# A change to a kernel

A Trainium2 kernel in raw Bass. Each change is traced through the code before it is run; then its result is given, and at the end why.

## The inputs

From the reference program:

~~~python
kernel_name = 'mk_macaron_d1_jaxref_r4_ead143'
_drawn_inputs = setup_inputs
def setup_inputs(seed: int=0):
    np.random.seed(seed)
    _w = jnp.asarray
    def _L0_attn_setup():
        import jax, jax.numpy as jnp
        import numpy as np
        B, T, D, H = (1, 1024, 256, 16)
        HD = D // H
        W_LOCAL = 64
        N_GLOBAL = 64
        key = jax.random.key(seed)
        ks = jax.random.split(key, 7)
        s = 0.02
        return {'hidden_states': jax.random.normal(ks[0], (B, T, D), dtype=jnp.float32), 'Wqkv': jax.random.normal(ks[1], (D, 3 * D), dtype=jnp.float32) * s, 'bqkv': jnp.zeros((3 * D,), dtype=jnp.float32), 'Wout': jax.random.normal(ks[2], (D, D), dtype=jnp.float32) * s, 'bout': jnp.zeros((D,), dtype=jnp.float32), 'Wg': jax.random.normal(ks[3], (D, 1), dtype=jnp.float32) * s, 'bg': jnp.zeros((1,), dtype=jnp.float32)}
    _L0_attn_in = _L0_attn_setup()
    def _L0_ffn_setup():
        import jax, jax.numpy as jnp
        import numpy as np
        import math
        EMBED_DIM = 256
        FFN_DIM = 1024
        N_EXPERTS = 8
        TOP_K = 2
        CAP_FACTOR = 1.25
        key = jax.random.key(seed)
        k0, k1, k2, k3 = jax.random.split(key, 4)
        B, S = (4, 512)
        x = jax.random.normal(k0, (B, S, EMBED_DIM), dtype=jnp.float32)
        Wr = jax.random.normal(k1, (EMBED_DIM, N_EXPERTS), dtype=jnp.float32) * 0.02
        W1 = jax.random.normal(k2, (N_EXPERTS, EMBED_DIM, FFN_DIM), dtype=jnp.float32) * 0.02
        W2 = jax.random.normal(k3, (N_EXPERTS, FFN_DIM, EMBED_DIM), dtype=jnp.float32) * 0.02
        return {'x': x, 'Wr': Wr, 'W1': W1, 'W2': W2}
    _L0_ffn_in = _L0_ffn_setup()
    _d = {'L0_attn_hidden_states': _L0_attn_in['hidden_states'], 'L0_attn_Wqkv': _L0_attn_in['Wqkv'], 'L0_attn_bqkv': _L0_attn_in['bqkv'], 'L0_attn_Wout': _L0_attn_in['Wout'], 'L0_attn_bout': _L0_attn_in['bout'], 'L0_attn_Wg': _L0_attn_in['Wg'], 'L0_attn_bg': _L0_attn_in['bg'], 'L0_ffn_Wr': _L0_ffn_in['Wr'], 'L0_ffn_W1': _L0_ffn_in['W1'], 'L0_ffn_W2': _L0_ffn_in['W2']}
    _x0 = _d['L0_attn_hidden_states']
    _d['L0_attn_hidden_states'] = jax.random.normal(jax.random.fold_in(jax.random.key(seed), 1), (4, 2048, 256), dtype=_x0.dtype)
    del _x0
    return _d
def setup_inputs(seed=0):
    import zlib
    import numpy as np
    out = dict(_drawn_inputs(seed))
    spreads = {'L0_attn_bqkv': (0.0, 0.1), 'L0_attn_bout': (0.0, 0.1)}
    factors = {'L0_attn_Wqkv': 6.934, 'L0_attn_Wg': 8.0}
    for name, (base, spread) in spreads.items():
        noise = np.random.default_rng([zlib.crc32(name.encode()), seed]).standard_normal(out[name].shape)
        drawn = base * np.exp(spread * noise) if base else spread * noise
        out[name] = jnp.asarray(drawn.astype(out[name].dtype))
    for name, factor in factors.items():
        out[name] = (out[name] * factor).astype(out[name].dtype)
    return out
~~~

## The kernel

This version passes the check below. Parts that the changes do not touch are left out, as marked.

~~~python
import concourse.bass as bass
from concourse import mybir
from contextlib import ExitStack
FP32, FP16, BF16, I32 = mybir.dt.float32, mybir.dt.float16, mybir.dt.bfloat16, mybir.dt.int32
ALU = mybir.AluOpType
ACT = mybir.ActivationFunctionType
AX = mybir.AxisListType
P = 128
BATCH, SEQ, D = 4, 2048, 256
TOK = BATCH * SEQ
HEADS, HD = 16, 16
PAIRS = HEADS // 2
WINDOW = 64
N_GLOBAL = 64
EXPERTS, FFN, TOP_K = 8, 1024, 2
CAP = -(-TOK * TOP_K * 5 // (4 * EXPERTS))
EPS = 1e-5
KD = D // P
KF = FFN // P
GROUP = 4
GTOK = GROUP * P
GROUPS = TOK // GTOK
SLOTS = 256
HALVES = SLOTS // P
TILES = (TOK * TOP_K + EXPERTS * (SLOTS - 1)) // SLOTS
FULL_TILES = TOK * TOP_K // SLOTS
LIST_PAD = EXPERTS * TOK
SEQP = SEQ + 2 * WINDOW
QT = 64
SPAN = 4 * QT
# ... lines 31 to 34 left out
VW = 2 * (HD + 1)
VROW = PAIRS * 2 * VW
WORDS = 4
# ... lines 38 to 43 left out
class Memory:
    semaphores = []
    def __init__(self, nc, ctx, phase):
        self.nc, self.ctx, self.phase = nc, ctx, phase
    def sb(self, name, shape, dt=FP32):
        return self.ctx.enter_context(self.nc.sbuf_tensor(f"{self.phase}_{name}", shape, dt))
    def ps(self, name, shape=(P, 512), dt=FP32):
        return self.ctx.enter_context(self.nc.psum_tensor(f"{self.phase}_{name}", list(shape), dt))
    def sem(self, name):
        s = self.ctx.enter_context(self.nc.semaphore(f"{self.phase}_{name}"))
        self.semaphores.append(s)
        return s
    def lasting_sem(self, name):
        return self.ctx.enter_context(self.nc.semaphore(name))
class Chain:
    def __init__(self, eng, sem, base=0):
        self.eng, self.sem, self.base, self.n = eng, sem, base, 0
    def __call__(self, ins):
        self.n += 1
        ins.then_inc(self.sem, 1)
        self.eng.wait_ge(self.sem, self.base + self.n)
def clear_semaphores(nc):
    with nc.Block() as block:
        @block.gpsimd
        def _(pool):
            for s in Memory.semaphores:
                pool.sem_clear(s)
    Memory.semaphores.clear()
def constants(m):
# ... lines 73 to 76 left out
    c["first"] = m.sb("first", [P, EXPERTS])
    c["base"] = m.sb("base", [P, EXPERTS])
    c["token"] = m.sb("token", [P, GROUP])
    c["power"] = m.sb("power", [P, GROUP])
    c["count"] = m.sb("count", [P, EXPERTS])
    c["start_of"] = m.sb("start_of", [1, TILES], I32)
# ... lines 83 to 88 stand in the diff
            c[name] = [[m.lasting_sem(f"{name}_{b}{h}") for h in range(HALVES)] for b in range(2)]
    c["w1"] = m.sb("w1", [P, EXPERTS, 2, KD * FFN], FP16)
    c["w2"] = m.sb("w2", [P, EXPERTS, 2, KF * D], FP16)
# ... lines 92 to 106 left out
def set_constants(pool, c, const_set):
    link = Chain(pool, const_set)
    link(pool.memset(c["ident"][:, :], 0.0))
    link(pool.affine_select(out=c["ident"][:, :], in_=c["ident"][:, :], compare_op=ALU.not_equal, fill=1.0,
                            base=0, pattern=[[-1, P]], channel_multiplier=1))
    link(pool.memset(c["power"][:, :], -0.5))
    link(pool.iota(c["first"][:, :], pattern=[[-1, EXPERTS]], base=EXPERTS, channel_multiplier=0,
                   allow_small_or_imprecise_dtypes=True))
    link(pool.iota(c["base"][:, :], pattern=[[TOK, EXPERTS]], base=0, channel_multiplier=0,
                   allow_small_or_imprecise_dtypes=True))
    link(pool.memset(c["ident16"][:, :], 0.0))
    link(pool.affine_select(out=c["ident16"][:, :], in_=c["ident16"][:, :], compare_op=ALU.not_equal, fill=1.0,
                            base=0, pattern=[[-1, P]], channel_multiplier=1))
    return link
def set_mask(link, pool, c):
    link(pool.memset(c["mask"][:, :, :], 0.0))
    for half in (0, QT):
        rows = slice(half, half + QT)
        left, right = c["mask"][rows, 0, :], c["mask"][rows, 1, :]
        link(pool.affine_select(out=left, in_=left, compare_op=ALU.is_ge, fill=MASKED,
# ... lines 127 to 136 stand in the diff
    xnT = [m.sb(f"xnT{b}", [P, KD, GTOK]) for b in two]
    wr = m.sb("wr", [P, KD, EXPERTS])
    before = m.sb("before", [P, P], BF16)
# ... lines 140 to 155 left out
    slot = m.sb("slot", [P, 2, GROUP])
# ... lines 157 to 159 left out
    psT = [m.ps(f"psT{k}") for k in range(KD)]
# ... lines 161 to 173 left out
    counts_i = m.sb("counts_i", [1, EXPERTS], I32)
    tiles_of = m.sb("tiles_of", [1, EXPERTS])
    last = m.sb("last", [1, EXPERTS])
# ... lines 177 to 190 left out
        zero32 = zeros[:, 0:2 * D].bitcast(FP32)
        fill_set, list_filled, filled, copied = (
            m.sem("fill_set"), m.sem("list_filled"), m.sem("filled"), m.sem("copied"))
# ... lines 194 to 202 left out
        one_row = m.sb("one_row", [1, P], FP16)
# ... lines 204 to 214 left out
    def exists(g):
        return 0 <= g < GROUPS
    with nc.Block() as block:
        @block.sync
        def _(sp):
# ... lines 220 to 246 left out
            def copy_x(g):
                rows = slice(g * GTOK, (g + 1) * GTOK)
                sp.dma_start(acc_d[rows, :].rearrange("(p j) d -> p (j d)", p=P),
                             x_src[rows, :].rearrange("(p j) d -> p (j d)", p=P)).then_inc(copied, 16)
            def fill_lists(name, done):
# ... lines 252 to 254 left out
                sp.dma_start(scratch[name][LIST_PAD:LIST_PAD + SLOTS, :].rearrange("(p s) e -> p s e", p=1),
                             empty[0:1, :, :]).then_inc(done, 16)
# ... lines 257 to 266 stand in the diff
                for side in (0, SEQP - WINDOW):
                    for r in range(2 * D // P):
                        sp.dma_start(ks[r, :, :, side:side + WINDOW], zk).then_inc(filled, 16)
                        n += 1
                    sp.dma_start(vs[side:side + WINDOW, :, :],
                                 zeros[0:WINDOW, :].rearrange("p (b n) -> p b n", b=BATCH)).then_inc(filled, 16)
                    sp.dma_start(scratch["padk"][0:1, side:side + WINDOW], padk[0:1, 0:WINDOW]).then_inc(filled, 16)
                    n += 2
                sp.dma_start(scratch["padk"][0:1, WINDOW:WINDOW + SEQ].rearrange("a (p s) -> (a p) s", p=16),
                             zeros[0:16, 0:SEQ // 16]).then_inc(filled, 16)
# ... lines 277 to 502 left out
        def _(dve):
# ... lines 504 to 566 left out
                    link(dve.tensor_tensor(key[:, :, :], key[:, :, :], over(c["first"]), ALU.mult))
# ... lines 568 to 600 left out
                    dve.tensor_scalar(entry[b][:, k, :, 0], c["token"][:, :], float(g * GTOK), None, ALU.add)
# ... lines 602 to 604 left out
            def step(g):
# ... lines 606 to 621 left out
                if g == -2:
# ... lines 623 to 625 left out
                    dve.tensor_copy(run[:, :], c["base"][:, :]).then_inc(counted, 1)
# ... lines 627 to 629 left out
            link(dve.tensor_tensor(c["count"][:, :], run[:, :], c["base"][:, :], ALU.subtract))
            count = c["count"][0:1, :]
            link(dve.tensor_reduce(most[:, :], count, AX.X, ALU.max))
            link(dve.tensor_scalar(c["over_cap"][:, :], most[:, :], float(cap), None, ALU.is_gt))
            link(dve.tensor_scalar(counts_i[:, :], count, float(SLOTS - 1), None, ALU.add))
# ... lines 635 to 640 stand in the diff
            for e in range(EXPERTS - 1):
                link(dve.tensor_scalar(past[:, :], tile[:, :], last[:, e:e + 1], None, ALU.is_ge))
                link(dve.tensor_tensor(expert[:, :], expert[:, :], past[:, :], ALU.add))
# ... lines 644 to 655 left out
def capacity_phase(nc, ctx, c, scratch, which, cap=CAP):
    m = Memory(nc, ctx, f"cap{which}")
    over_cap, iotas = c["over_cap"], m.sem("iotas")
    S = TOK * EXPERTS // P
# ... lines 660 to 664 left out
    one_row = m.sb("one_row", [P, S])
    same = m.sb("same", [P, P])
    earlier = m.sb("earlier", [P, P])
    bit = m.sb("bit", [P, 1], I32)
    one_i = m.sb("one_i", [P, 1], I32)
# ... lines 670 to 675 left out
    entries_in, entries_out = m.sem("entries_in"), m.sem("entries_out")
    rows_ready, sums_ready = m.sem("rows_ready"), m.sem("sums_ready")
    search, gates_done = m.sem("search"), m.sem("gates_done")
    pool_links = 8
    lists = scratch[f"list{which}"][0:LIST_PAD, :].rearrange("(p s) e -> p s e", p=P)
# ... lines 681 to 700 stand in the diff
            with dve.If(flag > 0):
                s = Chain(dve, search)
                dve.wait_ge(iotas, pool_links)
                dve.wait_ge(entries_in, 16)
                s(dve.tensor_copy(gates[:, :], entries[:, :, 1].bitcast(FP32)))
                s(dve.memset(floor_i[:, :], 0))
                s(dve.memset(bit[:, :], 1 << (SEARCH_BITS - 1)))
                with dve.Fori(0, SEARCH_BITS) as i:
                    t = Chain(dve, search, 3 + i * SEARCH_LINKS)
                    t(dve.tensor_tensor(guess[:, :], floor_i[:, :], bit[:, :], ALU.bitwise_or))
                    dve.tensor_scalar(above[:, :], gates[:, :], guess[:, :].bitcast(FP32), None, ALU.is_ge, ALU.add,
                                      accum_out=in_row[:, 0:1]).then_inc(rows_ready, 1)
                    dve.wait_ge(sums_ready, i + 1)
                    t(dve.tensor_scalar(enough[:, :], ps[:, 0:1], float(cap), -1.0, ALU.is_ge, ALU.mult))
                    t(dve.tensor_tensor(enough[:, :], enough[:, :], bit[:, :], ALU.bitwise_and))
                    t(dve.tensor_tensor(floor_i[:, :], floor_i[:, :], enough[:, :], ALU.bitwise_or))
                    t(dve.tensor_tensor(bit[:, :], bit[:, :], one_i[:, :], ALU.logical_shift_right))
                    assert t.n == SEARCH_LINKS
                s = Chain(dve, search, 3 + SEARCH_BITS * SEARCH_LINKS)
                level = floor_i[:, :].bitcast(FP32)
                s(dve.tensor_scalar(above[:, :], gates[:, :], level, None, ALU.is_gt, ALU.add,
                                    accum_out=in_row[:, 0:1]))
                s(dve.tensor_scalar(equal[:, :], gates[:, :], level, None, ALU.is_equal, ALU.add,
                                    accum_out=in_row[:, 1:2]))
                dve.sem_inc(rows_ready, 1)
                dve.wait_ge(sums_ready, SEARCH_BITS + 1)
                s(dve.tensor_scalar(room[:, :], ps[:, 0:1], -1.0, float(cap), ALU.mult, ALU.add))
                s(dve.tensor_tensor(room[:, :], room[:, :], ps[:, 1:2], ALU.subtract))
                s(dve.tensor_tensor_scan(rank[:, :], one_row[:, :], equal[:, :], 0.0, ALU.mult, ALU.add))
                s(dve.scalar_tensor_tensor(equal[:, :], rank[:, :], room[:, :], equal[:, :], ALU.is_le, ALU.mult))
                s(dve.tensor_tensor(above[:, :], above[:, :], equal[:, :], ALU.add))
                s(dve.tensor_tensor(entries[:, :, 1].bitcast(FP32), gates[:, :], above[:, :], ALU.mult))
                dve.sem_inc(gates_done, 1)
        @block.tensor
        def _(pe):
            flag = pe.value_load(over_cap[0:1, 0:1], min_val=0, max_val=1)
            with pe.If(flag > 0):
                with pe.Fori(0, SEARCH_BITS) as i:
                    pe.wait_ge(rows_ready, i + 1)
                    pe.matmul(ps[:, 0:1], same[:, :], in_row[:, 0:1], start=True, stop=True).then_inc(sums_ready, 1)
                pe.wait_ge(rows_ready, SEARCH_BITS + 1)
                pe.matmul(ps[:, 0:1], same[:, :], in_row[:, 0:1], start=True, stop=True)
                pe.matmul(ps[:, 1:2], earlier[:, :], in_row[:, 1:2], start=True, stop=True).then_inc(sums_ready, 1)
        @block.sync
        def _(sp):
            flag = sp.value_load(over_cap[0:1, 0:1], min_val=0, max_val=1)
            with sp.If(flag > 0):
                sp.dma_start(entries[:, :, :], lists).then_inc(entries_in, 16)
# ... lines 749 to 757 stand in the diff
    source = [m.sb(f"source{b}", [P, HALVES], I32) for b in two]
    entry = [m.sb(f"entry{b}", [P, HALVES, WORDS], I32) for b in two]
    x = [m.sb(f"x{b}", [P, HALVES, D]) for b in two]
# ... lines 761 to 763 left out
    psT = m.ps("psT")
    psH = [m.ps(f"psH{f}") for f in range(PAIRS_F)]
    psY = [m.ps(f"psY{b}") for b in two]
    def both(name):
        return [m.sem(f"{name}{b}") for b in two]
# ... lines 769 to 771 left out
    x_in, added = c[f"x_in{which}"], c[f"added{which}"]
# ... lines 773 to 778 stand in the diff
                body(2 * i + b, i, b)
# ... lines 780 to 787 left out
    with nc.Block() as block:
        @block.sync
        def _(sp):
            def load_entries(dst, n, done):
                start = sp.value_load(c["start_of"][0:1, bass.ds(n, 1)], min_val=0, max_val=LIST_PAD)
                sp.dma_start(dst[:, :, :],
                             list_d[bass.ds(start, SLOTS), :].rearrange("(h p) e -> p h e", p=P)).then_inc(done, 16)
            def tile(n, i, b):
                if follows(n, 2):
                    sp.wait_ge(normal[b], i + 1)
                    load_entries(wanted[b], n + 2, wanted_in[b])
                for h in two:
                    sp.wait_ge(added[b][h], 16 * i)
# ... lines 801 to 806 stand in the diff
            def gather(i, b):
# ... lines 808 to 830 left out
            def landed(n):
                for t in (n - 1, n):
                    for h in two:
                        pool.wait_ge(added[t % 2][h], 16 * (t // 2 + 1))
# ... lines 835 to 840 stand in the diff
        @block.tensor
        def _(pe):
# ... lines 843 to 851 left out
            def tile(n, i, b):
# ... lines 853 to 873 left out
                for h in two:
                    for f in range(KF):
# ... lines 876 to 878 left out
                        for wh, hh in terms:
                            ins = pe.matmul(psY[b][:, h * D:(h + 1) * D], hT[b][hh][:, f, h * P:(h + 1) * P],
                                            w2[:, wh, f * D:(f + 1) * D],
# ... lines 882 to 888 stand in the diff
            def normalise(i, b, h):
# ... lines 890 to 923 left out
        def _(dve):
            def sources(i, b):
                dve.wait_ge(wanted_in[b], 16 * i + 16)
                for h in two:
                    dve.wait_ge(x_in[b][h], 16 * i)
                dve.tensor_scalar(source[b][:, :], wanted[b][:, :, 0], TOK - 1, None,
                                  ALU.bitwise_and).then_inc(source_ready[b], 1)
            def tokens_lo(i, b):
                dve.wait_ge(xT_hi[b], i + 1)
                dve.tensor_tensor(xT[b][1][:, :, :].rearrange("p k n -> p (k n)"), psT[:, :],
                                  xT[b][0][:, :, :].rearrange("p k n -> p (k n)"),
                                  ALU.subtract).then_inc(xT_lo[b], 1)
            def tile(n, i, b):
                for f2 in range(PAIRS_F):
                    dve.wait_ge(h_hi[f2], n + 1)
                    dve.scalar_tensor_tensor(
                        hT[b][1][:, 2 * f2:2 * f2 + 2, :].rearrange("p f n -> p (f n)"), psH[f2][:, :], 0.0,
                        hT[b][0][:, 2 * f2:2 * f2 + 2, :].rearrange("p f n -> p (f n)"),
                        ALU.max, ALU.subtract).then_inc(h_lo[f2], 1)
                if follows(n, 1):
# ... lines 944 to 952 stand in the diff
    two = range(2)
    NG = 3 * D + 1
    W_COLUMNS = ((0, D, W_ATT), (D, 2 * D, W_ATT * SCORE_SCALE), (2 * D, NG, W_ATT))
# ... lines 956 to 968 left out
    qk = [m.sb(f"qk{b}", [P, 4, 2, GTOK], FP16) for b in two]
# ... lines 970 to 973 left out
    psT = [m.ps(f"psT{k}") for k in range(KD)]
# ... lines 975 to 985 left out
    qk_out, v_out, gate_out = both("qk_out"), both("v_out"), both("gate_out")
    v_sum, v_ready, v_hi, v_rows = both("v_sum"), both("v_ready"), both("v_hi"), both("v_rows")
    exp_ready, gate_ready = both("exp_ready"), both("gate_ready")
    turns = GROUPS // 2
# ... lines 990 to 992 left out
    with nc.Block() as block:
        @block.sync
        def _(sp):
# ... lines 996 to 1000 left out
            sp.dma_start(bias_v[:, :], weights["bqkv"][2 * D:3 * D].partition_broadcast(P)).then_inc(w_in, 16)
            sp.dma_start(bias_g[:, :], weights["bg"].partition_broadcast(P)).then_inc(w_in, 16)
            def load(i, s):
                i, b = group_turn(i, s)
                sp.wait_ge(xn_ready[b], i)
                sp.dma_start(x[b][:, :, :], group(scratch["acc1"], 2 * i + b)).then_inc(x_in[b], 16)
            def store(i, s):
                i, b = group_turn(i, s)
# ... lines 1009 to 1023 stand in the diff
                sp.wait_ge(gate_ready[b], i + 1)
                sp.dma_start(group(scratch["gate"], 2 * i + b), gate[b][:, :, :]).then_inc(gate_out[b], 16)
            def step(i, s):
                if group_exists(i, s + 3):
                    load(i, s + 3)
                if group_exists(i, s):
# ... lines 1030 to 1036 stand in the diff
        def _(pool):
            for b in two:
# ... lines 1039 to 1076 left out
        def _(act):
# ... lines 1078 to 1089 left out
            def high(i, s):
                i, b = group_turn(i, s)
                act.wait_ge(turned[b], i + 1)
                for k in range(KD):
                    ins = act.activation(xT[b][0][:, k, :], psT[k][:, :], ACT.Copy)
# ... lines 1095 to 1101 stand in the diff
                                   bias=bias_qk[:, n:n + 1]).then_inc(qk_hi[n % 2], 1)
            def gates(i, s):
# ... lines 1104 to 1241 left out
def attention_phase(nc, ctx, c, scratch):
    m = Memory(nc, ctx, "att")
    two, four = range(2), range(4)
    TILES_S = SPAN // QT
    DUOS_S = TILES_S * PAIRS // 2
    BODY = 2 * DUOS_S
    TURNS = SPANS // 2
# ... lines 1249 to 1254 stand in the diff
    v1 = [m.sb(f"v1{b}", [P, TILES_S, VROW], FP16) for b in two]
    vg = [m.sb(f"vg{b}", [P, VROW], FP16) for b in two]
# ... lines 1257 to 1262 left out
    prob32 = [m.sb(f"prob32{b}", [P, 4 * P]) for b in two]
    probT = [[m.sb(f"probT{b}{h}", [P, 4, P], FP16) for h in two] for b in four]
    share = [m.sb(f"share{b}", [P, 4, 2]) for b in two]
# ... lines 1266 to 1268 left out
    psT = [m.ps(f"psT{b}", [P, 4, P]) for b in two]
    psO = [m.ps(f"psO{b}", [P, 512]) for b in two]
    GLOBAL = 2 * LOCAL
    def both(name):
        return [m.sem(f"{name}{b}") for b in two]
    def each(name):
        return [m.sem(f"{name}{b}") for b in four]
    pad_ready, q_cleared, k_cleared, v_cleared = (
        m.sem("pad_ready"), m.sem("q_cleared"), m.sem("k_cleared"), m.sem("v_cleared"))
    q_in, k_in, gate_in, v_in, stored = both("q_in"), both("k_in"), both("gate_in"), both("v_in"), both("stored")
    scored, exped, used = each("scored"), each("exped"), each("used")
    peaked, lowered, exped_g = both("peaked"), both("lowered"), both("exped_g")
# ... lines 1281 to 1287 stand in the diff
        return s >= 0 and (not isinstance(i, int) or i * BODY + s < TURNS * BODY)
    def use(i, s, buffers):
# ... lines 1290 to 1295 stand in the diff
        batch = i // (SEQ // SPAN // 2)
        tok = 2 * SPAN * i + SPAN * b
# ... lines 1298 to 1307 left out
    with nc.Block() as block:
        @block.gpsimd
        def _(pool):
            link = Chain(pool, pad_ready)
            link(pool.memset(pad_rows[:, :], 0.0))
            link(pool.affine_select(out=pad_rows[:, :], in_=pad_rows[:, :], compare_op=ALU.not_equal, fill=PAD_Q,
                                    base=-PARTS * HD, pattern=[[-QT, 2]], channel_multiplier=1))
# ... lines 1315 to 1332 stand in the diff
                if s % DUOS_S == 1:
                    pool.wait_ge(stored[sb], 32 * i)
                pool.wait_ge(taken[half], use(i, s, 4) + 1)
                sums = parts[half][:, :, :, :].rearrange("p (w u) g n -> p u w g n", u=2)
                pool.tensor_tensor(out[sb][:, t, :, half, :, :], sums[:, :, :, 0, :], sums[:, :, :, 1, :],
# ... lines 1338 to 1344 stand in the diff
        @block.sync
        def _(sp):
            sp.wait_ge(k_cleared, 2)
            qs = scratch["qs"].rearrange("(r a n) t -> a n r t", a=2, n=2 * HD)
            ks = scratch["ks"].rearrange("(r a n) t -> a n r t", a=2, n=2 * HD)
            vs = scratch["vs"]
            def load_keys(i, b):
# ... lines 1352 to 1359 stand in the diff
                                     ks[a][of, :, bass.ds(global_keys, N_GLOBAL)]).then_inc(k_in[b], 16)
                        n += 2
                    r0 = QT * a + PARTS * HD
                    sp.dma_start(k[b][r0:r0 + 1, :, 0:SPAN_K],
                                 scratch["padk"][0:1, bass.ds(at, SPAN_K)].unsqueeze(1).to_broadcast(
                                     [1, PAIRS, SPAN_K])).then_inc(k_in[b], 16)
                    n += 1
                assert n == K_LOADS, n
            def load_queries(i, b):
# ... lines 1369 to 1376 stand in the diff
                tok, first, _, global_keys = places(i, b)
                for t in two:
# ... lines 1379 to 1382 left out
                for u in two:
                    rows, cols = slice(QT * u, QT * u + QT), slice(u * VROW // 2, (u + 1) * VROW // 2)
# ... lines 1385 to 1428 left out
        def _(pe):
# ... lines 1430 to 1448 left out
            def turn(i, s):
                i, s = duo(i, s)
# ... lines 1451 to 1460 stand in the diff
                             c["ident"][:, :]).then_inc(turned[b], 1)
            def values(i, s):
                i, s = duo(i, s)
                sb, t, r = where(s)
                b, bank = s % 2, s // 2 % 2
                if s % DUOS_S == 0:
# ... lines 1467 to 1473 stand in the diff
                fixed = vg[sb][:, :].rearrange("p (r h n) -> p r h n", r=PAIRS, h=2)
                terms = ((0, 0), (0, 1), (1, 0))
# ... lines 1476 to 1497 left out
        @block.scalar
# ... lines 1499 to 1514 stand in the diff
                act.wait_ge(lowered[s // 2 % 2], use(i, s, 4) + 1)
                if reused(i, s):
                    act.wait_ge(turned[s % 2], use(i, s, 2) - 1)
# ... lines 1518 to 1543 left out
        def _(dve):
# ... lines 1545 to 1560 left out
            def lower_global(i, s):
# ... lines 1562 to 1564 left out
                if reused(i, s):
                    dve.wait_ge(turned[0], use(i, s, 2) - 1)
                dve.tensor_tensor(probG[b][:, :, :, :], scores_global(s),
                                  peak[b][:, :, :].unsqueeze(3).to_broadcast([P, 2, 2, N_GLOBAL]),
# ... lines 1569 to 1594 stand in the diff
                _, _, b, n, sums = bank_of(i, s)
                dve.wait_ge(shared[b], n + 1)
                dve.wait_ge(added[b], n)
                for a in two:
                    rows, cols = slice(QT * a, QT * a + QT), slice((HD + 1) * a, (HD + 1) * a + HD)
# ... lines 1600 to 1602 left out
            def step(i, s):
# ... lines 1604 to 1609 left out
                if exists(i, s + 8):
# ... lines 1611 to 1641 stand in the diff
    dram("padk", [1, SEQP], FP16)
    dram("gate", [TOK, 2])
    dram("att", [TOK, D])
    dram("x2", [TOK, D])
    weights = dict(wqkv=wqkv, bqkv=bqkv, wout=wout, bout=bout, wg=wg, bg=bg, wr=wr, w1=w1, w2=w2)
    with ExitStack() as ctx:
        c = constants(Memory(nc, ctx, "const"))
# ... lines 1649 to 1665 stand in the diff
    import numpy as np
# ... lines 1667 to 1670 left out
    for name in _INS:
        a = np.ascontiguousarray(inputs[name])
        arrays[f"in_{name}"] = a
        args.append(nc.dram_tensor(f"in_{name}", a.shape, mybir.dt.from_np(a.dtype), kind="ExternalInput").ap())
# ... lines 1675 to 1678 left out
~~~

## The check

Each version is built for the chip and then run in the instruction-level simulator with its race detector on. The run must end, and the outputs must be finite and agree with the reference within bounds. A version can fail by a data race, a semaphore race, a deadlock, NaN or inf, wrong values, a read of memory that it has not written, or a refusal by the build. The simulator fills memory that was never written with NaN and refuses most reads of bytes that still belong to an earlier tile.

## Change 1, to the kernel above

~~~diff
--- before.py
+++ after.py
@@ -83,6 +83,7 @@
     c["expert_of"] = m.sb("expert_of", [1, TILES], I32)
     c["over_cap"] = m.sb("over_cap", [1, 1], I32)
     c["in_use"] = m.sb("in_use", [1, TILES], I32)
+    c["tail_of"] = m.sb("tail_of", [1, EXPERTS], I32)
     c["list_out"] = [m.lasting_sem(f"list_out{b}") for b in range(2)]
     for w in (1, 2):
         for name in (f"x_in{w}", f"added{w}"):
@@ -127,10 +128,10 @@
                                 base=0, pattern=[[1, QT]], channel_multiplier=-1))
         link(pool.affine_select(out=right, in_=right, compare_op=ALU.is_ge, fill=MASKED,
                                 base=0, pattern=[[-1, QT]], channel_multiplier=1))
-def router_phase(nc, ctx, c, scratch, which, x_src, weights, cap=CAP):
+def router_phase(nc, ctx, c, scratch, which, x_src, acc_d, weights, cap=CAP):
     m = Memory(nc, ctx, f"route{which}")
     first_time = which == 1
-    acc_d, list_d = scratch[f"acc{which}"], scratch[f"list{which}"]
+    list_d = scratch[f"list{which}"]
     two = range(2)
     x = [m.sb(f"x{b}", [P, GROUP, D]) for b in range(X_BUFS)]
     xn = [m.sb(f"xn{b}", [P, GROUP, D]) for b in range(XN_BUFS)]
@@ -257,10 +258,9 @@
                 return LIST_FILLS
             def fill():
                 n = fill_lists("list2", filled)
-                for name in ("acc1", "acc2"):
-                    for h in range(HALVES):
-                        sp.dma_start(scratch[name][TOK + h * P:TOK + (h + 1) * P, :], zero32).then_inc(filled, 16)
-                        n += 1
+                for h in range(HALVES):
+                    sp.dma_start(scratch["acc1"][TOK + h * P:TOK + (h + 1) * P, :], zero32).then_inc(filled, 16)
+                    n += 1
                 ks = scratch["ks"].rearrange("(r p) (b t) -> r p b t", p=P, b=BATCH)
                 zk = zeros[:, 0:BATCH * WINDOW].rearrange("p (b t) -> p b t", b=BATCH)
                 vs = scratch["vs"].rearrange("(b t) n -> t b n", b=BATCH)
@@ -635,6 +635,11 @@
             link(dve.tensor_scalar(counts_i[:, :], counts_i[:, :], SLOTS.bit_length() - 1, None,
                                    ALU.arith_shift_right))
             link(dve.tensor_copy(tiles_of[:, :], counts_i[:, :]))
+            link(dve.tensor_copy(counts_i[:, :], count))
+            link(dve.tensor_scalar(counts_i[:, :], counts_i[:, :], SLOTS.bit_length() - 1, None,
+                                   ALU.arith_shift_right))
+            link(dve.scalar_tensor_tensor(c["tail_of"][:, :], counts_i[:, :], float(SLOTS), c["base"][0:1, :],
+                                          ALU.mult, ALU.add))
             link(dve.tensor_tensor_scan(last[:, :], ones[:, :], tiles_of[:, :], 0.0, ALU.mult, ALU.add))
             link(dve.memset(expert[:, :], 0.0))
             link(dve.memset(begin[:, :], 0.0))
@@ -681,20 +686,22 @@
     with nc.Block() as block:
         @block.gpsimd
         def _(pool):
-            link = Chain(pool, iotas)
-            for t, least in ((same, 0), (earlier, 1)):
-                v = t[:, :].rearrange("p (e r) -> p e r", r=P // EXPERTS)
-                link(pool.memset(t[:, :], 1.0))
-                link(pool.affine_select(out=v, in_=v, compare_op=ALU.is_ge, fill=0.0, base=0,
-                                        pattern=[[-(P // EXPERTS), EXPERTS], [0, P // EXPERTS]],
-                                        channel_multiplier=1))
-                end = P // EXPERTS - 1 if least == 0 else -1
-                link(pool.affine_select(out=v, in_=v, compare_op=ALU.is_ge, fill=0.0, base=end,
-                                        pattern=[[P // EXPERTS, EXPERTS], [least, P // EXPERTS]],
-                                        channel_multiplier=-1))
-            link(pool.memset(one_row[:, :], 1.0))
-            link(pool.memset(one_i[:, :], 1))
-            assert link.n == pool_links, link.n
+            flag = pool.value_load(over_cap[0:1, 0:1], min_val=0, max_val=1)
+            with pool.If(flag > 0):
+                link = Chain(pool, iotas)
+                for t, least in ((same, 0), (earlier, 1)):
+                    v = t[:, :].rearrange("p (e r) -> p e r", r=P // EXPERTS)
+                    link(pool.memset(t[:, :], 1.0))
+                    link(pool.affine_select(out=v, in_=v, compare_op=ALU.is_ge, fill=0.0, base=0,
+                                            pattern=[[-(P // EXPERTS), EXPERTS], [0, P // EXPERTS]],
+                                            channel_multiplier=1))
+                    end = P // EXPERTS - 1 if least == 0 else -1
+                    link(pool.affine_select(out=v, in_=v, compare_op=ALU.is_ge, fill=0.0, base=end,
+                                            pattern=[[P // EXPERTS, EXPERTS], [least, P // EXPERTS]],
+                                            channel_multiplier=-1))
+                link(pool.memset(one_row[:, :], 1.0))
+                link(pool.memset(one_i[:, :], 1))
+                assert link.n == pool_links, link.n
         @block.vector
         def _(dve):
             flag = dve.value_load(over_cap[0:1, 0:1], min_val=0, max_val=1)
@@ -749,9 +756,10 @@
                 sp.wait_ge(gates_done, 1)
                 sp.dma_start(lists, entries[:, :, :]).then_inc(entries_out, 16)
                 sp.wait_ge(entries_out, 16)
-def ffn_phase(nc, ctx, c, scratch, which, x_src):
+def ffn_phase(nc, ctx, c, scratch, which, x_src, acc_d):
     m = Memory(nc, ctx, f"ffn{which}")
-    acc_d, list_d = scratch[f"acc{which}"], scratch[f"list{which}"]
+    list_d = scratch[f"list{which}"]
+    spare_rows = acc_d.shape[0] > TOK
     two = range(2)
     PAIRS_F = KF // 2
     wanted = [m.sb(f"wanted{b}", [P, HALVES, WORDS], I32) for b in two]
@@ -773,6 +781,18 @@
     hidden = [m.sem(f"hidden{f}") for f in range(PAIRS_F)]
     h_hi = [m.sem(f"h_hi{f}") for f in range(PAIRS_F)]
     h_lo = [m.sem(f"h_lo{f}") for f in range(PAIRS_F)]
+    if not spare_rows:
+        tail = m.sb("tail", [P, EXPERTS, HALVES, WORDS], I32)
+        token = m.sb("token", [P, EXPERTS, HALVES])
+        before = m.sb("before", [P, EXPERTS, HALVES])
+        unused = m.sb("unused", [P, EXPERTS, HALVES])
+        other = m.sb("other", [P, EXPERTS, HALVES])
+        slot = m.sb("slot", [P, HALVES])
+        number = m.sb("number", [P, SLOTS])
+        under = [m.sb(f"under{b}", [P, HALVES, SLOTS], BF16) for b in two]
+        one = m.sb("one", [P, 1], BF16)
+        tail_in, tail_set, tail_out, counting = m.sem("tail_in"), m.sem("tail_set"), m.sem("tail_out"), m.sem("counting")
+        under_ready, under_summed, tail_ready = m.sem("under_ready"), m.sem("under_summed"), m.sem("tail_ready")
     def tile_loop(eng, body, between=None):
         with eng.Fori(0, FULL_TILES // 2) as i:
             for b in two:
@@ -801,6 +821,16 @@
                 load_entries(entry[b], n, entry_in[b])
             for b in two:
                 load_entries(wanted[b], b, wanted_in[b])
+            if not spare_rows:
+                tails = []
+                for e in range(EXPERTS):
+                    first = sp.value_load(c["tail_of"][0:1, e:e + 1], min_val=0, max_val=LIST_PAD)
+                    tails.append(list_d[bass.ds(first, SLOTS), :].rearrange("(h p) e -> p h e", p=P))
+                    sp.dma_start(tail[:, e, :, :], tails[e]).then_inc(tail_in, 16)
+                sp.wait_ge(tail_ready, 1)
+                for e in range(EXPERTS):
+                    sp.dma_start(tails[e], tail[:, e, :, :]).then_inc(tail_out, 16)
+                sp.wait_ge(tail_out, 16 * EXPERTS)
             tile_loop(sp, tile)
         @block.gpsimd
         def _(pool):
@@ -835,6 +865,12 @@
                 for t in range(n + 1, min(n + 3, TILES)):
                     for h in two:
                         pool.wait_ge(x_in[t % 2][h], 16 * (t // 2 + 1))
+            if not spare_rows:
+                pool.iota(slot[:, :], pattern=[[P, HALVES]], base=0, channel_multiplier=1,
+                          allow_small_or_imprecise_dtypes=True).then_inc(tail_set, 1)
+                pool.iota(number[:, :], pattern=[[1, SLOTS]], base=0, channel_multiplier=0,
+                          allow_small_or_imprecise_dtypes=True).then_inc(tail_set, 1)
+                pool.memset(one[:, :], 1.0).then_inc(tail_set, 1)
             for b in two:
                 gather(0, b)
             tile_loop(pool, tile, lambda: landed(FULL_TILES - 1))
@@ -882,7 +918,19 @@
                                             start=(f == 0 and (wh, hh) == terms[0]),
                                             stop=(f == KF - 1 and (wh, hh) == terms[-1]))
                 ins.then_inc(summed[b], 1)
+            def count_under():
+                pe.wait_ge(tail_set, 3)
+                for e in range(EXPERTS):
+                    pe.wait_ge(under_ready, e + 1)
+                    for n in two:
+                        for h in two:
+                            ins = pe.matmul(psY[1][:, e * HALVES + n:e * HALVES + n + 1],
+                                            under[e % 2][:, h, n * P:(n + 1) * P], one[:, :],
+                                            start=(h == 0), stop=(h == 1))
+                    ins.then_inc(under_summed, 1)
             turn_tokens(0, 0)
+            if not spare_rows:
+                count_under()
             tile_loop(pe, tile)
         @block.scalar
         def _(act):
@@ -944,9 +992,32 @@
                     tokens_lo(i + b, 1 - b)
                 if follows(n, 2):
                     sources(i + 1, b)
+            def fill_tails():
+                link = Chain(dve, counting)
+                dve.wait_ge(tail_set, 3)
+                dve.wait_ge(tail_in, 16 * EXPERTS)
+                link(dve.tensor_copy(token[:, :, :], tail[:, :, :, 0]))
+                link(dve.tensor_tensor(before[:, :, :], token[:, :, :],
+                                       slot[:, :].unsqueeze(1).to_broadcast([P, EXPERTS, HALVES]), ALU.subtract))
+                dve.tensor_scalar(unused[:, :, :], token[:, :, :], float(TOK), None, ALU.is_ge)
+                for e in range(EXPERTS):
+                    if e >= 2:
+                        dve.wait_ge(under_summed, e - 1)
+                    for h in two:
+                        ins = dve.tensor_scalar(under[e % 2][:, h, :], number[:, :], before[:, e, h:h + 1], None,
+                                                ALU.is_ge)
+                    ins.then_inc(under_ready, 1)
+                dve.wait_ge(under_summed, EXPERTS)
+                link(dve.tensor_tensor(other[:, :, :], psY[1][:, 0:EXPERTS * HALVES].rearrange(
+                    "p (e h) -> p e h", e=EXPERTS), slot[:, :].unsqueeze(1).to_broadcast([P, EXPERTS, HALVES]), ALU.add))
+                link(dve.tensor_tensor(other[:, :, :], other[:, :, :], token[:, :, :], ALU.subtract))
+                link(dve.tensor_tensor(other[:, :, :], other[:, :, :], unused[:, :, :], ALU.mult))
+                dve.tensor_tensor(tail[:, :, :, 0], token[:, :, :], other[:, :, :], ALU.add).then_inc(tail_ready, 1)
             for b in two:
                 sources(0, b)
             tokens_lo(0, 0)
+            if not spare_rows:
+                fill_tails()
             tile_loop(dve, tile)
 def qkv_phase(nc, ctx, c, scratch, weights):
     m = Memory(nc, ctx, "qkv")
@@ -1009,15 +1080,13 @@
                 tok = 2 * GTOK * i + GTOK * b
                 padded = tok + 2 * WINDOW * (i // (SEQ // GTOK // 2)) + WINDOW
                 for half in two:
-                    rows = scratch["qs" if half == 0 else "ks"].rearrange("(x h d) t -> h x d t", h=2, d=HD)
+                    rows = scratch["qs" if half == 0 else "ks"].rearrange("(r p h) t -> r p h t", h=2, p=P)
                     first = tok if half == 0 else padded
                     for r in range(KD):
                         n = 2 * half + r
                         sp.wait_ge(qk_hi[n % 2], 4 * i + 2 * b + n // 2 + 1)
                         sp.wait_ge(qk_lo[n % 2], 4 * i + 2 * b + n // 2 + 1)
-                        for h in two:
-                            sp.dma_start(rows[h][r * PAIRS:(r + 1) * PAIRS, :, bass.ds(first, GTOK)],
-                                         qk[b][:, n, h, :]).then_inc(qk_out[b], 16)
+                        sp.dma_start(rows[r][:, :, bass.ds(first, GTOK)], qk[b][:, n, :, :]).then_inc(qk_out[b], 16)
                 sp.wait_ge(v_rows[b], i + 1)
                 sp.dma_start(scratch["vs"][bass.ds(padded, GTOK), :].rearrange("(j p) n -> p j n", p=P),
                              vrow[b][:, :, :]).then_inc(v_out[b], 16)
@@ -1030,7 +1099,7 @@
                     store(i, s)
             group_steps(sp, 3, step)
             for b in two:
-                sp.wait_ge(qk_out[b], 128 * turns)
+                sp.wait_ge(qk_out[b], 64 * turns)
                 sp.wait_ge(v_out[b], 16 * turns)
                 sp.wait_ge(gate_out[b], 16 * turns)
         @block.gpsimd
@@ -1095,7 +1164,7 @@
                 ins.then_inc(xT_hi[b], 1)
             def queries_keys(i, s):
                 i, b = group_turn(i, s)
-                act.wait_ge(qk_out[b], 128 * i)
+                act.wait_ge(qk_out[b], 64 * i)
                 for n in range(4):
                     act.wait_ge(qk_sum[n % 2], 4 * i + 2 * b + n // 2 + 1)
                     act.activation(qk[b][:, n, 0, :], psQ[n % 2][:, :], ACT.Identity,
@@ -1249,6 +1318,8 @@
     AHEAD = 10
     PARTS = 3
     DUOS_T = PAIRS // 2
+    BY_DVE, BY_POOL = 0, 1
+    SPLIT_BY = (BY_DVE, BY_POOL, BY_DVE, BY_POOL, BY_DVE, BY_POOL, BY_POOL, BY_POOL)
     q = [m.sb(f"q{b}", [P, PAIRS, TILES_S, 2, QT], FP16) for b in two]
     k = [m.sb(f"k{b}", [P, PAIRS, SPAN_K + N_GLOBAL], FP16) for b in two]
     v0 = [m.sb(f"v0{b}", [P, TILES_S + 1, VROW], FP16) for b in two]
@@ -1281,7 +1352,7 @@
     inverted, shared = both("inverted"), both("shared")
     turned, kept, split, p_hi = both("turned"), both("kept"), both("split"), m.sem("p_hi")
     taken, added = both("taken"), both("added")
-    Q_LOADS, K_LOADS, V_LOADS = 2 * 2 * TILES_S, 2 * (2 * 2 + 1), 2 + 2 * 2
+    Q_LOADS, K_LOADS, V_LOADS = 2 * 2 * TILES_S, 2 * (3 * 2 + 1), 2 + 2 * 2
     def duo(i, s):
         return i + s // BODY, s % BODY
     def exists(i, s):
@@ -1290,6 +1361,11 @@
         return (BODY // buffers) * i + s // buffers
     def reused(i, s):
         return not isinstance(i, int) or i * BODY + s >= 4
+    def by(s):
+        return SPLIT_BY[s % len(SPLIT_BY)]
+    def split_so_far(i, s):
+        per_body = sum(by(n) == by(s) for n in range(BODY))
+        return per_body * i + sum(by(n) == by(s) for n in range(s))
     def where(s):
         return s // DUOS_S, s % DUOS_S // DUOS_T, s % DUOS_T
     def places(i, b):
@@ -1315,18 +1391,19 @@
             for b in two:
                 pool.memset(v1[b][:, :, :].bitcast(FP32), 0.0).then_inc(v_cleared, 1)
                 pool.memset(vg[b][:, :].bitcast(FP32), 0.0).then_inc(v_cleared, 1)
-            def split_odd(i, s):
+            def split_high(i, s):
                 i, s = duo(i, s)
-                b = s // 2 % 2
-                pool.wait_ge(kept[1], use(i, s, 2) + 1)
+                n = split_so_far(i, s)
+                b = sum(by(m) == BY_POOL for m in range(s)) % 2
+                pool.wait_ge(kept[BY_POOL], n + 1)
                 pool.wait_ge(used[s % 4], use(i, s, 4))
                 pool.nop(nofuse=True)
                 pool.tensor_copy(probT[s % 4][0][:, :, :].rearrange("p k n -> p (k n)"),
                                  prob32[b][:, :]).then_inc(p_hi, 1)
-                pool.wait_ge(p_hi, use(i, s, 2) + 1)
+                pool.wait_ge(p_hi, n + 1)
                 pool.tensor_tensor(probT[s % 4][1][:, :, :].rearrange("p k n -> p (k n)"), prob32[b][:, :],
                                    probT[s % 4][0][:, :, :].rearrange("p k n -> p (k n)"),
-                                   ALU.subtract).then_inc(split[1], 1)
+                                   ALU.subtract).then_inc(split[BY_POOL], 1)
             def outputs(i, s):
                 i, s = duo(i, s)
                 sb, t, half = s // DUOS_S, s % DUOS_S // DUOS_T, s // 2 % 2
@@ -1338,7 +1415,9 @@
                                    ALU.add).then_inc(added[half], 1)
             def step(i, s):
                 if exists(i, s + 4):
-                    split_odd(i, s + 5)
+                    for n in (5, 4):
+                        if by(s + n) == BY_POOL:
+                            split_high(i, s + n)
                 if exists(i, s):
                     outputs(i, s + 1)
             steps(pool, step)
@@ -1352,8 +1431,9 @@
                 tok, first, at, global_keys = places(i, b)
                 n = 0
                 for a in two:
-                    for r0, parts_n in ((0, 2), (2 * HD, 1)):
-                        rows, of = slice(QT * a + r0, QT * a + r0 + parts_n * HD), slice(0, parts_n * HD)
+                    for rows, of in ((slice(QT * a, QT * a + 2 * HD, 2), slice(0, 2 * HD, 2)),
+                                     (slice(QT * a + 1, QT * a + 2 * HD, 2), slice(0, 2 * HD, 2)),
+                                     (slice(QT * a + 2 * HD, QT * a + 3 * HD), slice(1, 2 * HD, 2))):
                         sp.dma_start(k[b][rows, :, 0:SPAN_K], ks[a][of, :, bass.ds(first, SPAN_K)]
                                      ).then_inc(k_in[b], 16)
                         sp.dma_start(k[b][rows, :, SPAN_K:SPAN_K + N_GLOBAL],
@@ -1369,8 +1449,8 @@
                 tok = places(i, b)[0]
                 for t in range(TILES_S):
                     for a in two:
-                        for r0, parts_n in ((0, 1), (HD, 2)):
-                            rows, of = slice(QT * a + r0, QT * a + r0 + parts_n * HD), slice(0, parts_n * HD)
+                        for rows, of in ((slice(QT * a, QT * a + 2 * HD), slice(0, 2 * HD)),
+                                         (slice(QT * a + 2 * HD, QT * a + 3 * HD), slice(0, 2 * HD, 2))):
                             sp.dma_start(q[b][rows, :, t, a, :], qs[a][of, :, bass.ds(tok + QT * t, QT)]
                                          ).then_inc(q_in[b], 16)
             def load_values(i, b):
@@ -1451,10 +1531,10 @@
                 b = s % 2
                 pe.wait_ge(exped[s % 4], use(i, s, 4) + 1)
                 pe.wait_ge(exped_g[s // 2 % 2], use(i, s, 4) + 1)
-                if b == 0:
-                    pe.wait_ge(split[0], use(i, s, 2))
-                else:
-                    pe.wait_ge(kept[1], use(i, s, 2))
+                if reused(i, s - 2) or reused(i, s):
+                    freed = split if by(s - 2) == BY_DVE else kept
+                    j, last = (i, s - 2) if s >= 2 else (i - 1, s - 2 + BODY)
+                    pe.wait_ge(freed[by(last)], split_so_far(j, last) + 1)
                 for n in range(3):
                     pe.transpose(psT[b][:, n, :], prob[s % 4][:, n * P:(n + 1) * P], c["ident"][:, :])
                 pe.transpose(psT[b][:, 3, :], probG[s // 2 % 2][:, b, :, :].rearrange("p u n -> p (u n)"),
@@ -1467,7 +1547,7 @@
                     pe.wait_ge(v_in[sb], 16 * V_LOADS * (i + 1))
                 if b == 0:
                     pe.wait_ge(taken[bank], use(i, s, 4))
-                pe.wait_ge(split[b], use(i, s, 2) + 1)
+                pe.wait_ge(split[by(s)], split_so_far(i, s) + 1)
                 o = psO[bank][:, b * 4 * VW:(b + 1) * 4 * VW].rearrange("p (u g n) -> p u g n", u=2, g=2)
                 rest = v1[sb][:, t, :].rearrange("p (r h n) -> p r h n", r=PAIRS, h=2)
                 whole = v0[sb][:, t:t + 2, :].rearrange("p t (r h n) -> p t r h n", r=PAIRS, h=2)
@@ -1499,16 +1579,16 @@
         def _(act):
             def keep(i, s):
                 i, s = duo(i, s)
-                b = s % 2
+                b, n = s % 2, split_so_far(i, s)
                 act.wait_ge(turned[b], use(i, s, 2) + 1)
-                if b == 0:
+                if by(s) == BY_DVE:
                     act.wait_ge(used[s % 4], use(i, s, 4))
                     dst = probT[s % 4][0][:, :, :].rearrange("p k n -> p (k n)")
                 else:
                     if reused(i, s):
-                        act.wait_ge(split[1], use(i, s, 2) - 1)
-                    dst = prob32[s // 2 % 2][:, :]
-                act.activation(dst, psT[b][:, :, :].rearrange("p k n -> p (k n)"), ACT.Copy).then_inc(kept[b], 1)
+                        act.wait_ge(split[BY_POOL], n - 1)
+                    dst = prob32[sum(by(m) == BY_POOL for m in range(s)) % 2][:, :]
+                act.activation(dst, psT[b][:, :, :].rearrange("p k n -> p (k n)"), ACT.Copy).then_inc(kept[by(s)], 1)
             def exps(i, s):
                 i, s = duo(i, s)
                 bank = s % 4
@@ -1569,26 +1649,28 @@
                                   ALU.subtract).then_inc(lowered[b], 1)
             def low(i, s):
                 i, s = duo(i, s)
-                dve.wait_ge(kept[0], use(i, s, 2) + 1)
+                dve.wait_ge(kept[BY_DVE], split_so_far(i, s) + 1)
                 dve.tensor_tensor(probT[s % 4][1][:, :, :].rearrange("p k n -> p (k n)"),
-                                  psT[0][:, :, :].rearrange("p k n -> p (k n)"),
+                                  psT[s % 2][:, :, :].rearrange("p k n -> p (k n)"),
                                   probT[s % 4][0][:, :, :].rearrange("p k n -> p (k n)"),
-                                  ALU.subtract).then_inc(split[0], 1)
+                                  ALU.subtract).then_inc(split[BY_DVE], 1)
             def bank_of(i, s):
                 i, s = duo(i, s)
                 b = s // 2 % 2
                 return where(s)[0], where(s)[1], b, use(i, s, 4), psO[b][:, 0:8 * VW].rearrange(
                     "p (u g n) -> p u g n", u=4, g=2)
+            def inverse(b):
+                return psO[b][:, 8 * VW:8 * VW + 8].rearrange("p (u g) -> p u g", u=4)
             def invert(i, s):
                 _, _, b, n, sums = bank_of(i, s)
                 dve.wait_ge(used[s % 4], n + 1)
-                dve.reciprocal(share[b][:, :, :], sums[:, :, :, HD]).then_inc(inverted[b], 1)
+                dve.reciprocal(inverse(b), sums[:, :, :, HD]).then_inc(inverted[b], 1)
             def weigh(i, s):
                 sb, t, b, n, _ = bank_of(i, s)
                 if s % DUOS_S == 1:
                     dve.wait_ge(gate_in[sb], 32 * (i + 1))
                 dve.wait_ge(inverted[b], n + 1)
-                dve.tensor_tensor(share[b][:, :, :], share[b][:, :, :],
+                dve.tensor_tensor(share[b][:, :, :], inverse(b),
                                   gate[sb][:, t, :].unsqueeze(1).to_broadcast([P, 4, 2]),
                                   ALU.mult).then_inc(shared[b], 1)
             def outputs(i, s):
@@ -1611,31 +1693,18 @@
                     lower_global(i, s + 9)
                 if exists(i, s):
                     weigh(i, s + 1)
-                if exists(i, s + 4):
+                if exists(i, s + 4) and by(s + 4) == BY_DVE:
                     low(i, s + 4)
                 if exists(i, s):
                     outputs(i, s + 1)
             steps(dve, step)
-def copy_phase(nc, ctx, scratch, out):
-    m = Memory(nc, ctx, "copy")
-    copied = m.sem("copied")
-    PIECES = 8
-    rows = TOK // PIECES
-    with nc.Block() as block:
-        @block.sync
-        def _(sp):
-            for n in range(PIECES):
-                sp.dma_start(out[n * rows:(n + 1) * rows, :].rearrange("(p r) d -> p (r d)", p=P),
-                             scratch["acc2"][n * rows:(n + 1) * rows, :].rearrange("(p r) d -> p (r d)", p=P)
-                             ).then_inc(copied, 16)
-            sp.wait_ge(copied, 16 * PIECES)
 def macaron(nc, x, wqkv, bqkv, wout, bout, wg, bg, wr, w1, w2, out):
     scratch = {}
     def dram(name, shape, dt=FP32):
         scratch[name] = nc.dram_tensor(f"scratch_{name}", shape, dt, kind="Internal").ap()
     for which in (1, 2):
-        dram(f"acc{which}", [TOK + SLOTS, D])
         dram(f"list{which}", [LIST_PAD + SLOTS, WORDS], I32)
+    dram("acc1", [TOK + SLOTS, D])
     dram("qs", [2 * D, TOK], FP16)
     dram("ks", [2 * D, BATCH * SEQP], FP16)
     dram("vs", [BATCH * SEQP, VROW], FP16)
@@ -1649,17 +1718,17 @@
         def phase(build, *args):
             with ExitStack() as inner:
                 build(nc, inner, *args)
-        phase(router_phase, c, scratch, 1, x.rearrange("b t d -> (b t) d"), weights)
+        x_rows, out_rows = x.rearrange("b t d -> (b t) d"), out.rearrange("b t d -> (b t) d")
+        phase(router_phase, c, scratch, 1, x_rows, scratch["acc1"], weights)
         phase(capacity_phase, c, scratch, 1)
-        phase(ffn_phase, c, scratch, 1, x.rearrange("b t d -> (b t) d"))
+        phase(ffn_phase, c, scratch, 1, x_rows, scratch["acc1"])
         clear_semaphores(nc)
         phase(qkv_phase, c, scratch, weights)
         phase(attention_phase, c, scratch)
         clear_semaphores(nc)
-        phase(router_phase, c, scratch, 2, scratch["acc1"], weights)
+        phase(router_phase, c, scratch, 2, scratch["acc1"], out_rows, weights)
         phase(capacity_phase, c, scratch, 2)
-        phase(ffn_phase, c, scratch, 2, scratch["x2"])
-        phase(copy_phase, scratch, out.rearrange("b t d -> (b t) d"))
+        phase(ffn_phase, c, scratch, 2, scratch["x2"], out_rows)
 _INS = ["L0_attn_hidden_states", "L0_attn_Wqkv", "L0_attn_bqkv", "L0_attn_Wout", "L0_attn_bout", "L0_attn_Wg",
         "L0_attn_bg", "L0_ffn_Wr", "L0_ffn_W1", "L0_ffn_W2"]
 def kernel(**inputs):
~~~

### Trace

1. Hunks, in order.
- `constants`: new `tail_of` [1,8] I32.
- `router_phase`: `acc_d` becomes an argument; `fill` zeroes spare rows of `acc1` only.
- Router DVE tail: three more links through `counts_i` into `tail_of`.
- `capacity_phase`: the Pool setup moves under `pool.If(flag > 0)`.
- `ffn_phase`: `spare_rows`; new tiles `tail` to `one`, seven semaphores, and code on SP, Pool, PE and DVE; `psY[1]` is used as a counter bank.
- `qkv_phase`: `qs`/`ks` rows change to `(r p h)`, with `qk_out` at 64 per turn instead of 128.
- Attention: `SPLIT_BY`, `K_LOADS`, `split_so_far`, `split_high`, the strided key and query loads, PE `turn`/`values` waits, ACT `keep`, DVE `low`, and the reciprocal in `psO` columns 272 to 279.
- `copy_phase` and `acc2` go; phase 2 accumulates into `out_rows`.

2. `tail_of`. Is the arithmetic sound? `counts_i` is linked into `tiles_of` before being overwritten. The count is shifted by 8, then multiplied by 256 and added to `base`, so count 2100 of expert 1 gives 2048 + 8192 = 10240. All values are below 2^24. Each step is a `link`, so each completes before the next reads it. Closed.

3. Capacity. Does any wait lose its increments when the flag is 0? `dve.wait_ge(iotas, pool_links)` is itself inside `dve.If(flag > 0)`, on the same word. With flag 1 Pool still makes 8 links. Closed.

4. FFN tails. For the last partial tile of each expert, `other` is slot + (number of members with token − slot ≤ n), which is the n-th non-member. The matmul `under[e % 2][:, h, n * P:(n + 1) * P]` against `one` sums over partitions and accumulates over h with `start=(h == 0)`. Each column's group closes before the next starts, so the bank-wide bit clear does no harm; the Trainium skill's PSUM page says that only bits are cleared, not data. `under` has two buffers; e = 2 waits `under_summed` ≥ 1, e = 7 waits ≥ 6. Closed.

5. Is there a cycle in the FFN prologue? SP waits `tail_ready`; DVE reaches it after `sources(0, b)`, `tokens_lo(0, 0)`, `tail_set` 3 and `tail_in` 128. PE runs `turn_tokens(0, 0)` first, then `count_under`. Pool raises `tail_set` before its gathers. None of these needs SP's tile loop. The initial `wanted` loads and the tail stores are ordered, because DVE's `wanted_in` waits precede `tail_ready`. PE's later use of `psY[1]` follows `h_lo`, which DVE issues after its linked read of that bank. No cycle in the printed lines.

6. QKV layout. A row is now r·256 + 2p + h, so each head has 32 rows with high and low interleaved. Each group makes 2 × 2 = 4 DMAs, 64 counts, matching `64 * i` and `64 * turns`. In attention, q rows 0 to 31 hold hi and lo alternating, with hi in 32 to 47. k holds hi on even rows, hi on odd rows and lo on 32 to 47. Products are hi·hi, lo·hi and hi·lo, three terms as needed. Key loads per half: 3 × 2 + 1 = 7, and 14 in all, which is `K_LOADS`. The partition step of 2 is in dim 0 of a DMA; the Trainium skill does not forbid it for a DMA. Nothing found.

7. `inverse`. Eight fp32 columns at 8·34 = 272 lie inside the 512-column bank. VectorE may write 4-byte elements to PSUM. `weigh` waits `inverted` before reading. The next PE group in that bank waits `taken[bank]`, which comes after DVE's `shared`. Closed as far as printed.

8. `SPLIT_BY` counters. TILES_S = 4, DUOS_S = 16, BODY = 32. The pattern is D P D P D P P P, so POOL owns duos 1, 3, 5, 6, 7 of every eight, 20 per body, and DVE owns 0, 2, 4. Since 20 is even, `prob32` parity is continuous across bodies. For POOL, `split_so_far(0, s)` is: s=1→0, 3→1, 5→2, 6→3, 7→4. The numbering is in ascending duo order.

9. Does Pool's issue order agree with that numbering? The step is:
`for n in (5, 4):` / `if by(s + n) == BY_POOL:` / `split_high(i, s + n)`.
The old step called `split_odd(i, s + 5)`, waiting on the odd-duo semaphore `kept[1]`, and `outputs(i, s + 1)` tests `s % DUOS_S == 1`; so s is even. `steps` itself is left out, but those indices need even s.
- s = −4: duo 1 on Pool (duo 0 is DVE's). `p_hi` goes to 1, wait ≥ 1 met.
- s = −2: duo 3. `p_hi` 2, wait ≥ 2 met.
- s = 0: duo 5. `p_hi` 3, wait ≥ 3 met.
- s = 2: n = 5 comes first, so duo 7 before duo 6.

10. Duo 7 by hand. n = 4. `pool.wait_ge(kept[BY_POOL], n + 1)` needs 5. Can ACT supply it? `keep(6)` needs `split[BY_POOL]` ≥ 2 and `keep(7)` needs ≥ 3; duos 1, 3 and 5 give 3. So ACT's own buffer waits permit both, and 5 can be reached. `used[3]` must be ≥ 1, which duo 3 supplies.
Pool then copies `prob32` and does `.then_inc(p_hi, 1)`: `p_hi` goes from 3 to 4. The next line is `pool.wait_ge(p_hi, n + 1)`, which needs 5.

11. Can anything else raise `p_hi`? Its only printed increment is in `split_high`, on Pool. The missing fifth increment belongs to duo 6, which Pool issues only after `split_high` of duo 7 returns. Pool's queue is in order, so it stands at its own wait for ever. If ACT or the `used` wait were to stall sooner, Pool would still be stuck in the same call.

12. What follows? `split[BY_POOL]` remains 3. PE's `values` for duo 6 waits `split[1]` ≥ 4 and stops; then `used` stops, and DVE after it. Middle and last trips are never reached; each would have the same 6/7 inversion.

13. DVE `low` handles only even duos 0, 2, 4, in ascending order, so `split[BY_DVE]` is consistent. The PE `turn` wait takes the count for duo s − 2 from the right owner. No additional fault there.

14. Weighing. The FFN rewrite and the layout change hold as far as printed. The attention phase precedes the second router and FFN, so its fault is met first: a self-wait on Pool at the first (6, 7) pair, independent of timing. Forecast: the run hangs in the attention phase.

Verdict before the run: it deadlocks (chance of passing: 4 in 100).

### Result

The version failed with a data race.

~~~text
PsumBankConflict: PSUM bank conflict (core 0): Activation READ(att_psT0) and the earlier PE WRITE(att_psT0) both use PSUM bank 4, partitions 0-31, and nothing orders them: the earlier instruction is PE instruction #8188 and engine Activation is only synchronized with PE instructions through #8170.
Prior Instruction I-9619 :  PE Matmult out=[dt.float32@att_psT0_set+384:[[512, 128], [1, 128]]] in=[dt.float32@const_ident_set:[[128, 128], [1, 128]], dt.float32@att_probG1_set:[[256, 128], [1, 128]]] start_tensor_calc=True stop_tensor_calc=True is_transpose=True tile_size=(128, 128) tile_position=(0, 0)  update:S[att_turned0]++1
Current Instruction I-11396 : ACT Activation wait:S[att_used0]>=0 out=[dt.float16@att_probT00_set:[[512, 128], [1, 512]]] in=[dt.float32@att_psT0_set:[[512, 128], [1, 512]], 0, 1, 0] func=ActivationFunctionType.Copy  update:S[att_kept0]++1
~~~

## Trying a fix

PE instruction #8188 is the fourth transpose into `psT[0]` from `probG[1]`: duo 2. ACT's read, with `used0` >= 0, is `keep` of duo 0, synchronized with PE only through #8170. The new guard `if reused(i, s - 2) or reused(i, s):` is false below duo 4, so `turn` of duos 2 and 3 skips the wait for the bank's earlier reader; the removed waits asked for count 1. It must begin at duo 2. Behind it stands step 10's self-wait: duo 7 raises `p_hi` to 4 and waits for 5. Pool must take duo 6 first, so that `p_hi` and `split` follow `split_so_far`. ACT's calling order is left out; if it keeps 7 before 6, `kept` 4 would not mean duo 6, so both users of `kept` should await the pair's total.

~~~diff
--- before.py
+++ after.py
@@ -1367,4 +1367,6 @@
         per_body = sum(by(n) == by(s) for n in range(BODY))
         return per_body * i + sum(by(n) == by(s) for n in range(s))
+    def pair_total(i, s):
+        return split_so_far(i, s) + sum(by(n) == by(s) for n in range(s, (s | 1) + 1))
     def where(s):
         return s // DUOS_S, s % DUOS_S // DUOS_T, s % DUOS_T
@@ -1396,5 +1398,5 @@
                 n = split_so_far(i, s)
                 b = sum(by(m) == BY_POOL for m in range(s)) % 2
-                pool.wait_ge(kept[BY_POOL], n + 1)
+                pool.wait_ge(kept[BY_POOL], pair_total(i, s))
                 pool.wait_ge(used[s % 4], use(i, s, 4))
                 pool.nop(nofuse=True)
@@ -1416,5 +1418,5 @@
             def step(i, s):
                 if exists(i, s + 4):
-                    for n in (5, 4):
+                    for n in (4, 5):
                         if by(s + n) == BY_POOL:
                             split_high(i, s + n)
@@ -1532,8 +1534,8 @@
                 pe.wait_ge(exped[s % 4], use(i, s, 4) + 1)
                 pe.wait_ge(exped_g[s // 2 % 2], use(i, s, 4) + 1)
-                if reused(i, s - 2) or reused(i, s):
+                if reused(i, s + 2):
                     freed = split if by(s - 2) == BY_DVE else kept
                     j, last = (i, s - 2) if s >= 2 else (i - 1, s - 2 + BODY)
-                    pe.wait_ge(freed[by(last)], split_so_far(j, last) + 1)
+                    pe.wait_ge(freed[by(last)], pair_total(j, last))
                 for n in range(3):
                     pe.transpose(psT[b][:, n, :], prob[s % 4][:, n * P:(n + 1) * P], c["ident"][:, :])
~~~

Duo 2 now waits `split[0]` >= 1 and duo 3 `kept[1]` >= 1. Pool's order 1, 3, 5, 6, 7 meets its own counts. `pair_total` differs from the old count only for duo 6, 5 instead of 4, and `keep` of duo 7 needs only `split[1]` >= 3, so the wait should close no cycle. The risk is the order in left-out ACT and PE steps, or a fault in the second FFN that the first hid; passing is likelier than not. Chance of passing: 72 in 100.

The patched version passed the check.

The run confirms that the patched version passes; it was not run on a chip. The new guard cures the race. `for n in (4, 5):` answers the self-wait, but no run tested it alone. `pair_total` guesses at ACT's left-out order. If ACT keeps 6 before 7, it adds order and gives up an overlap: Pool's split of duo 6 also awaits `keep` of duo 7. The forecast's "only for duo 6" means duo 6 of every eight, and `keep` of duo 7 also waits `turned[1]`.

## Why change 1 failed

`reused` tests `i * BODY + s >= 4`, the depth of the four-buffer tiles, while `psT[b]` has two buffers, `b = s % 2`. Before the change `pe.wait_ge(split[0], use(i, s, 2))` ran with no guard. `split[0]` protects the bank because `low` follows `keep`.

The rule, two engines on one bank and quadrant, comes from the message and the Trainium skill's PSUM page. By that page, overlapping accesses on a chip raise `PSUM_COLLISION`, and colliding reads mostly return wrong data. Without a collision too, duo 2's transposes may overwrite duo 0's values before `keep` reads them, so a chip is exposed to harm.

The trace in hindsight. Step 13 went wrong: "The PE `turn` wait takes the count for duo s − 2 from the right owner. No additional fault there." It checked the semaphore and its count but assumed that the wait runs at every reuse of the bank. The guard was never evaluated at s = 2 and s = 3, where it skips both waits.

Step 14 therefore ranked the wrong fault first: duo 2's write comes before duos 6 and 7.

The Pool self-wait of steps 9 to 11 recounts correctly from the code. No run showed it: the check stopped at the race, and the patched version takes duo 6 first, in the same patch as the new guard.

To carry over. When a change puts a guard on a buffer-reuse wait, evaluate the guard at the first reuse of that buffer, using its own depth: a test written for four buffers leaves the first reuse of a two-bank PSUM pair unordered, unless another wait orders it.
